# Decay attention layer followed by a gated mixture-of-experts feed-forward block

A Trainium2 kernel in raw Bass, and a series of changes to it. Each change is traced through the code, then its result is given.

The kernel runs 16 attention heads in three rotating `stage` buffers, 12 heads in a loop of four turns and the rest unrolled. `timeline` gives the order of the work units; the tensor and vector engines both walk it, with score tiles for row maxima in the three `SA` banks and tiles for the softmax in the three `SB` banks. The scalar engine takes the exponentials and rounds the split parts, `pool` and the vector engine build each head's vectors, and `sp` moves them into `stage`. After attention, `xn` is transposed through `SA`, split into `xH` and `xL`, routed and sent through eight experts. Counting semaphores such as `a_made`, `a_free`, `b_raw`, `exp_done` and `pv_used` order every exchange between engines.

## The inputs

The reference program's inputs, by name, type and shape:

~~~text
L0_attn_x: float32 [1, 2048, 128]
L0_attn_Wq: float32 [128, 128]
L0_attn_bq: float32 [128]
L0_attn_Wk: float32 [128, 128]
L0_attn_bk: float32 [128]
L0_attn_Wv: float32 [128, 128]
L0_attn_bv: float32 [128]
L0_attn_Wo: float32 [128, 128]
L0_attn_bo: float32 [128]
L0_attn_decay_params: float32 [16, 2]
L0_attn_mix_weights: float32 [16, 2]
L0_ffn_Wr: float32 [128, 8]
L0_ffn_br: float32 [8]
L0_ffn_W1: float32 [8, 128, 512]
L0_ffn_b1: float32 [8, 512]
L0_ffn_W2: float32 [8, 512, 128]
L0_ffn_b2: float32 [8, 128]
~~~

## The kernel

This version passes the check below. Parts that the changes do not touch are left out, as marked.

~~~python
from contextlib import ExitStack
import numpy as np
import concourse.bass as bass
from concourse import mybir
ALU = mybir.AluOpType
ACT = mybir.ActivationFunctionType
AX = mybir.AxisListType
F32 = mybir.dt.float32
BF16 = mybir.dt.bfloat16
F16 = mybir.dt.float16
F32R = mybir.dt.float32r
P = 128
S = 2048
E = 128
H, D, N = 16, 8, 2
T = S // P
QB = 512
NB = S // QB
BT = QB // P
X, F = 8, 512
FC = F // P
EPS = 1e-5
TOP_P = 0.8
WIDTHS = (1024, 512, 256, 128)
LV = len(WIDTHS)
V = LV + 1
ROWS = N * D
PAIRS = ((0, 0), (0, 1), (0, 2), (1, 0), (1, 1), (2, 0))
RUNS = ((0, 3), (3, 2), (5, 1))
KR = len(PAIRS) * ROWS
SH = KR + 3
ASLOTS, BSLOTS, PSLOTS = 3, 3, 6
U = 3
STEPS_IN_LOOP = 12
GROUP = 4
LAG = 3
EARLY = 1
AHEAD = 20
BUILD_ORDER = (V - 1,) + tuple(range(LV))
BUILD_LINKS = 2 + N
UNITS = T * NB
BASE_TICK, FACTOR_TICKS, HIGH_TICKS = 15, (17, 21, 23, 25), (27, 29, 31, 37, 39)
MIDDLE_TICKS, POWERS_TICK = (41, 43, 45, 47, 53), 59
MAXIMA_SUMS = 2
def block_pieces(own, other, tile):
    if own != other:
        v = 0 if own // 2 != other // 2 else 1
        return [(v, 0, QB)]
    a = tile % BT
    return [(2, 256 * (1 - a // 2), 256), (3, 128 * (a ^ 1), 128), (V - 1, 128 * a, 128)]
def key_order(block):
    diag = [BT * block + a for a in range(BT)]
    rest = [j for j in range(T) if j // BT != block]
    out = []
    for a in range(BT):
        out += [diag[a]] + rest[3 * a:3 * a + 3]
    return out
def diagonals(n):
    return sum(key_order(u // T)[u % T] // BT == u // T for u in range(n))
def build_program(nc, a, out):
    ctx = ExitStack()
    with ctx:
        def sb(name, shape, dt=F32):
            return ctx.enter_context(nc.sbuf_tensor(name, shape, dt))
        def sem(name):
            return ctx.enter_context(nc.semaphore(name))
# ... lines 67 to 98 left out
        with ExitStack() as attention:
            def attn(name, shape, dt=F32):
                return attention.enter_context(nc.sbuf_tensor(name, shape, dt))
# ... lines 102 to 119 left out
        SA = [ctx.enter_context(nc.psum_tensor(f"SA{i}", [P, QB], F32)) for i in range(ASLOTS)]
        SB = [ctx.enter_context(nc.psum_tensor(f"SB{i}", [P, QB], F32)) for i in range(BSLOTS)]
        PV = ctx.enter_context(nc.psum_tensor("PV", [P, QB], F32))
        MISC = ctx.enter_context(nc.psum_tensor("MISC", [P, QB], F32))
# ... lines 124 to 135 left out
        v_made = sem("v_made")
        v_ready = sem("v_ready")
        small = sem("small")
        small_act = sem("small_act")
# ... lines 140 to 145 left out
        xs_ready = sem("xs_ready")
        high_ready = sem("high_ready")
        rest_ready = sem("rest_ready")
        middle_ready = sem("middle_ready")
        build_chain = sem("build_chain")
        parts_ready = sem("parts_ready")
        mask_ready = sem("mask_ready")
# ... lines 153 to 162 left out
        pv_used = sem("pv_used")
        pv_out = sem("pv_out")
        pvs_free = sem("pvs_free")
        ou_step = sem("ou_step")
        rz_ready = sem("rz_ready")
        o_ready = sem("o_ready")
        nm_step = sem("nm_step")
        nmT_made = sem("nmT_made")
        nmT_ready = sem("nmT_ready")
        x1_in = sem("x1_in")
        small_in = sem("small_in")
        w1_in, w2_in = sem("w1_in"), sem("w2_in")
        oT_made, oT_ready = sem("oT_made"), sem("oT_ready")
        wo_made = sem("wo_made")
        x1_biased = sem("x1_biased")
        x1_ready = sem("x1_ready")
        rt_made = sem("rt_made")
        lg_ready = sem("lg_ready")
        rt_step, rt_act = sem("rt_step"), sem("rt_act")
        gT_made, gT_ready = sem("gT_made"), sem("gT_ready")
        g_out = sem("g_out")
        g_in = [sem(f"g_in{i}") for i in range(NB * 2)]
        x2T_ready = sem("x2T_ready")
        xL_ready = sem("xL_ready")
        w_rounded, w_split = sem("w_rounded"), sem("w_split")
        up_made = sem("up_made")
        up_out = sem("up_out")
        up_scaled = sem("up_scaled")
        h_high = sem("h_high")
        h_ready = sem("h_ready")
        h_free = sem("h_free")
        y_out, yT_made = sem("y_out"), sem("yT_made")
        y_done, stored = sem("y_done"), sem("stored")
        n_consts = 8 * 16
        class Turn:
            def __init__(self, eng, index, value):
                self.eng, self.index, self.value = eng, index, value
        def count_turns(it, per_turn, n):
            if it is None:
                return n
            it.eng.reg_add(it.value, it.index * per_turn, n)
            return it.value
        def count(it, per_head, n):
            return count_turns(it, U * per_head, n)
        def apart(eng):
            eng.sem_inc(passed, 1)
        def head(it, k):
            return k if it is None else it.index * U + k
        def gathered(it, k):
            n = 16 * 2 * len(RUNS) * NB
            return count_turns(it, n, (k // U + 1) * n)
        def shifts(it, k):
            n = 16 * LV * NB
            return count_turns(it, n, (k // U + 1) * n)
        def turns(eng, body):
            value = eng.alloc_register("wait_value")
            with eng.Fori(0, STEPS_IN_LOOP // U) as index:
                body(Turn(eng, index, value), range(U))
            body(None, range(STEPS_IN_LOOP, H))
        def builds(it, k):
            return it is not None or k + U < H
        def timeline(it, heads):
            units = [(k, n) for k in heads for n in range(UNITS)]
            seq = []
            for u in range(len(units) + LAG + 9):
                if u < len(units):
                    k, n = units[u]
                    m = n + AHEAD
                    ahead = it is not None or k + 1 + m // UNITS < H
                    seq.append(("b", k, n))
                if 1 <= u <= len(units):
                    seq.append(("shift",) + units[u - 1])
                if u < len(units):
                    if ahead:
                        seq.append(("a", k, n))
                    if n == UNITS - AHEAD + 3 and (it is not None or k + 1 < H):
                        seq.append(("maxima", k, 0))
                    if n == 12 and builds(it, k):
                        seq.append(("base", k, 0))
                if u >= LAG and u - LAG < len(units) and (u - LAG) % GROUP == GROUP - 1:
                    k, n = units[u - LAG]
                    seq.append(("pv", k, n // GROUP))
                w = u - LAG - 5
                if T <= w + 1 < len(units) + BT and (w + 1) % T < BT:
                    k, n = units[(w + 1) // T * T - 1]
                    seq.append(("sum", k, n // T * BT + (w + 1) % T))
            return seq
        def widen(ap, n):
            return ap.unsqueeze(2).broadcast_to([P, T, n])
# ... lines 252 to 254 left out
        FW = X * F
# ... lines 256 to 277 left out
        big2 = f2[:, oz:oz + T * X * X].rearrange("p (t a b) -> p t a b", a=X, b=X)
        x2T = xn[:].rearrange("p t e -> p (t e)")
        gateT = xn[:].rearrange("p t e -> p (t e)")
        free = parts[:].rearrange("p a v q -> p (a v q)").bitcast(F32)
        up = [free[:, 0:QB], free[:, QB:2 * QB], pvs[:, 0, :], pvs[:, 1, :]]
        hH, hL = ([hidden[:, part, i, :] for i in range(4)] for part in range(2))
        yT = probs[:, 2:2 + NB, :]
        def build_vectors(eng, it, k):
            hd = head(it, k)
            done = [0]
            def link(ins):
                done[0] += 1
                ins.then_inc(build_chain, 1)
                eng.wait_ge(build_chain, count(it, BUILD_LINKS, BUILD_LINKS * k + done[0]))
            if it is not None or k >= 1:
                eng.wait_ge(base_made, count(it, 1, k))
            apart(eng)
            eng.tensor_copy(wst[:], wqk[:, bass.ds(hd, 1), :]).then_inc(wst_ready, 1)
            eng.wait_ge(base_ready, count(it, 1, k + 1))
            link(eng.tensor_copy(mixh[:], mixt[:, bass.ds(hd, 1), :]))
            if it is not None or k >= 1:
                eng.wait_ge(parts_ready, count(it, V, V * k))
            apart(eng)
            eng.tensor_scalar(xs[:, V - 1, :], base[:], cols[:, 2:3], None, ALU.mult).then_inc(xs_ready, 1)
            link(eng.tensor_scalar(base[:], base[:], mixh[:, 0:1], None, ALU.mult))
            for v in range(LV):
                eng.wait_ge(fac_ready, count(it, LV, LV * k + v + 1))
                eng.tensor_tensor(xs[:, v, :], xs[:, v, :], base[:], ALU.mult).then_inc(xs_ready, 1)
            for n, v in enumerate(BUILD_ORDER):
                eng.wait_ge(high_ready, count(it, V, V * k + n + 1))
                eng.tensor_tensor(xs[:, v], xs[:, v], parts[:, 0, v], ALU.subtract).then_inc(rest_ready, 1)
            for n, v in enumerate(BUILD_ORDER):
                eng.wait_ge(middle_ready, count(it, V, V * k + n + 1))
                eng.tensor_tensor(parts[:, 2, v], xs[:, v], parts[:, 1, v], ALU.subtract)\
                    .then_inc(parts_ready, 1)
            eng.wait_ge(maske_ready, count(it, 1, k + 1))
            for n in range(N):
                apart(eng)
                link(eng.tensor_scalar(maske[:, n, :], maske[:, n, :], mixh[:, n + 1:n + 2], None, ALU.mult))
            if it is not None or k >= U:
                eng.wait_ge(pv_used, count(it, UNITS, UNITS * (k - U + 1) + PSLOTS))
            eng.tensor_tensor(masks[:, k % U, :], maske[:, 0, :], maske[:, 1, :], ALU.add).then_inc(mask_ready, 1)
            eng.tensor_copy(vh[:, k % U, :, 0:D], x1[:, :, bass.ds(hd * D, D)]).then_inc(mask_ready, 1)
        block = ctx.enter_context(nc.Block())
        @block.sync
        def _(sp):
            for i in range(NB):
# ... lines 325 to 333 left out
            for s in range(U):
                if s == U - 1:
                    sp.wait_ge(normed, T)
                sp.dma_start(stage[s][SH:P, 0], a["c_rest"][SH - KR:]).then_inc(in_rest, 16)
            def gather(it, k):
                s = k % U
                sp.wait_ge(parts_ready, count(it, V, V * (k + 1)))
                for c, n in RUNS:
                    for side in range(2):
                        for i in range(NB):
                            p0 = 2 * ROWS * i + ROWS * side
                            src = parts[p0:p0 + ROWS, 0:n, :, :] if side else \
                                parts[p0:p0 + ROWS, PAIRS[c][0]:PAIRS[c][0] + 1, :, :].broadcast_to([ROWS, n, V, QB])
                            sp.dma_start(stage[s][ROWS * c:ROWS * (c + n), side, i, :, :],
                                         src).then_inc(staged[s], 16)
            def maxima_rows(it, k):
                s = k % U
                sp.wait_ge(nmT_ready, count(it, 1, k + 1))
                apart(sp)
                for i in range(NB):
                    for v in range(LV):
                        sp.dma_start(stage[s][KR:SH, 0, i, v, :], nmT[3 * BT * i:3 * BT * (i + 1), :])\
                            .then_inc(shifted[s], 16)
            for h in range(U - 1):
                gather(None, h)
            maxima_rows(None, 0)
            gather(None, U - 1)
            def turn(it, heads):
                for k in heads:
                    if it is not None or k + 1 < H:
                        maxima_rows(it, k + 1)
                    sp.wait_ge(exp_done, count(it, UNITS, UNITS * (k + 1) + BSLOTS))
                    apart(sp)
                    if builds(it, k):
                        gather(it, k + U)
                    if it is None and k == H - U:
                        sp.wait_ge(mask_ready, 2 * H)
                        sp.dma_start(x1, a["x"].rearrange("(t p) e -> p t e", p=P)).then_inc(x1_in, 16)
                        for dst, name, s in ((wrv, "wr", small_in), (brv, "br", small_in), (b1v, "b1", small_in),
                                             (b2v, "b2", small_in), (tiev, "c_tie", small_in), (w1, "w1", w1_in),
                                             (w2, "w2", w2_in)):
                            sp.dma_start(dst, a[name]).then_inc(s, 16)
            turns(sp, turn)
# ... lines 377 to 385 left out
            for i in range(NB):
                sp.wait_ge(y_done, i + 1)
                sp.dma_start(out[QB * i:QB * (i + 1), :].rearrange("(t p) e -> p t e", p=P),
                             x1[:, BT * i:BT * (i + 1), :]).then_inc(stored, 16)
            sp.wait_ge(stored, 16 * NB)
        @block.gpsimd
        def _(pool):
            pool.memset(vh[:], 0.0).then_inc(ones_set, 1)
            pool.wait_ge(ones_set, 1)
            pool.memset(vh[:, :, :, D:D + 1], 1.0).then_inc(ones_set, 1)
            pool.sem_inc(o_ready, 1)
            pool.wait_ge(mask_ready, 2)
            for h in range(1, U):
                build_vectors(pool, None, h)
            def output(it, k):
                hd = head(it, k)
                pool.wait_ge(rz_ready, count(it, 1, k + 1))
                pool.tensor_tensor(
                    xn[:, :, bass.ds(hd * D, D)], ou[:, :, 0:D],
                    widen(rz[:], D), ALU.mult).then_inc(o_ready, 1)
            def turn(it, heads):
                for k in heads:
                    if builds(it, k):
                        build_vectors(pool, it, k + U)
                    output(it, k)
                    if it is None and k == H - 2:
                        pool.wait_ge(x1_in, 16)
                        pool.tensor_tensor(x1, x1, bvo[:, 1:2, :].broadcast_to([P, T, E]), ALU.add)\
                            .then_inc(x1_biased, 1)
            turns(pool, turn)
            for n, (whole, high, low) in enumerate(((w1, w1h, w1l), (w2, w2h, w2l))):
                pool.wait_ge(w_rounded, n + 1)
                pool.tensor_tensor(low, whole, high.bitcast(F32), ALU.subtract).then_inc(w_split, 1)
            for g in range(NB * X * FC):
                pool.wait_ge(h_high, g + 1)
                pool.tensor_tensor(hL[g % 4], up[g % 4], hH[g % 4].bitcast(F32), ALU.subtract).then_inc(h_ready, 1)
        @block.scalar
        def _(act):
            act.sem_inc(exp_done, BSLOTS)
# ... lines 425 to 431 left out
            for g in range(NB):
                act.wait_ge(transposed, g + 1)
                act.activation(xT[:, QB * g:QB * (g + 1)], (MISC, PV)[g % 2][:, :], ACT.Copy).then_inc(xT_ready, 1)
            act.wait_ge(tables, 1)
            def build(it, k):
                hd = head(it, k)
                act.wait_ge(base_made, count(it, 1, k + 1))
                if it is not None or k >= 1:
                    act.wait_ge(xs_ready, count(it, V, V * k))
                act.activation(base[:], MISC[:, :], ACT.Identity, bias=bqk[:, bass.ds(hd, 1)],
                               scale=cols[:, 0:1]).then_inc(base_ready, 1)
            def factor(it, k, v):
                if v == 0 and (it is not None or k >= 1):
                    act.wait_ge(parts_ready, count(it, V, V * k))
                act.activation(xs[:, v, :], dist[:, QB * v:QB * (v + 1)], ACT.Exp,
                               scale=dec[:, bass.ds(head(it, k), 1)]).then_inc(fac_ready, 1)
            def high(it, k, v):
                act.wait_ge(xs_ready, count(it, V, V * k + v + 1))
                if v == 0 and (it is not None or k >= 1):
                    act.wait_ge(staged[(k - 1) % U], gathered(it, k - 1))
                act.activation(parts[:, 0, BUILD_ORDER[v], :], xs[:, BUILD_ORDER[v], :], ACT.Copy)\
                    .then_inc(high_ready, 1)
            def middle(it, k, v):
                act.wait_ge(rest_ready, count(it, V, V * k + v + 1))
                act.activation(parts[:, 1, BUILD_ORDER[v], :], xs[:, BUILD_ORDER[v], :], ACT.Copy)\
                    .then_inc(middle_ready, 1)
            def powers(it, k):
                if it is not None or k >= 1:
                    act.wait_ge(mask_ready, count(it, 2, 2 * k))
                act.activation(maske[:, 0, :], absd[:], ACT.Exp, scale=dec[:, bass.ds(head(it, k) * 2 + H, 1)])
                act.activation(maske[:, 1, :], absd[:], ACT.Exp,
                               scale=dec[:, bass.ds(head(it, k) * 2 + (H + 1), 1)]).then_inc(maske_ready, 1)
            for h in range(U):
                build(None, h)
                for v in range(LV):
                    factor(None, h, v)
                for v in range(V):
                    high(None, h, v)
                for v in range(V):
                    middle(None, h, v)
                powers(None, h)
            def turn(it, heads):
                units = [(k, n) for k in heads for n in range(UNITS)]
                for u in range(0, len(units), GROUP):
                    units[u], units[u + 1] = units[u + 1], units[u]
                for u, (k, n) in enumerate(units):
                    i, r = divmod(n, T)
                    if r % GROUP == 0:
                        act.wait_ge(b_diag, count(it, T, T * k + diagonals(n) + 1))
                    else:
                        act.wait_ge(b_plain, count(it, UNITS - T, (UNITS - T) * k + n - diagonals(n) + 1))
                    if r == LAG + 1 and u > T:
                        evacuate(it, *((k, i - 1) if i else (k - 1, NB - 1)))
                    act.wait_ge(pv_used, count(it, UNITS, k * UNITS + n + 1))
                    act.activation(probs[:, (k * UNITS + n) % PSLOTS, :], SB[(k * UNITS + n) % BSLOTS][:, :],
                                   ACT.Exp).then_inc(exp_done, 1)
                    if builds(it, k):
                        if n == BASE_TICK:
                            build(it, k + U)
                        if n in FACTOR_TICKS:
                            factor(it, k + U, FACTOR_TICKS.index(n))
                        if n in HIGH_TICKS:
                            high(it, k + U, HIGH_TICKS.index(n))
                        if n in MIDDLE_TICKS:
                            middle(it, k + U, MIDDLE_TICKS.index(n))
                        if n == POWERS_TICK:
                            powers(it, k + U)
                evacuate(it, heads[-1], NB - 1)
            def evacuate(it, k, i):
                act.wait_ge(pv_used, count(it, UNITS, k * UNITS + T * (i + 1) + PSLOTS))
                act.wait_ge(pvs_free, count(it, NB, k * NB + i + 1))
                act.activation(pvs[:, i % 2, :], PV[:, :], ACT.Copy).then_inc(pv_out, 1)
            turns(act, turn)
            for g in range(NB):
                act.wait_ge(oT_made, g + 1)
                act.activation(xT[:, QB * g:QB * (g + 1)], SA[g % 2][:, :], ACT.Copy).then_inc(oT_ready, 1)
            act.wait_ge(w1_in, 16)
            act.activation(w1h, w1, ACT.Copy).then_inc(w_rounded, 1)
            act.wait_ge(bn_done, 4 * T)
            act.activation(rstd[:], mv[:, :, 1], ACT.Sqrt, bias=cols[:, 4:5]).then_inc(sqrt_done, 1)
            for g in range(NB):
                act.wait_ge(transposed, NB + g + 1)
                block = slice(QB * g, QB * (g + 1))
                act.activation(x2T[:, block], SA[g % 2][:, :], ACT.Copy).then_inc(x2T_ready, 1)
                act.wait_ge(x2T_ready, g + 1)
                act.activation(xH[:, block], x2T[:, block], ACT.Copy).then_inc(xT_ready, 1)
            act.wait_ge(rt_step, 2)
            act.activation(lg[:], lg[:], ACT.Exp).then_inc(rt_act, 1)
            act.wait_ge(w2_in, 16)
            act.activation(w2h, w2, ACT.Copy).then_inc(w_rounded, 1)
            for g in range(NB):
                act.wait_ge(gT_made, g + 1)
                act.activation(gateT[0:X, QB * g:QB * (g + 1)], SB[g % 2][0:X, :], ACT.Copy).then_inc(gT_ready, 1)
            def high_part(g):
                act.wait_ge(up_scaled, g + 1)
                if g >= 4:
                    act.wait_ge(h_free, g - 3)
                act.activation(hH[g % 4], up[g % 4], ACT.Copy).then_inc(h_high, 1)
            def y_copy(i):
                act.wait_ge(h_free, X * FC * (i + 1))
                act.activation(yT[:, i, :], (PV, MISC)[i % 2][:, :], ACT.Copy).then_inc(y_out, 1)
            for g in range(NB * X * FC):
                i, u = divmod(g, X * FC)
                e, c = divmod(u, FC)
                act.wait_ge(up_made, g + 1)
                if g >= 4:
                    act.wait_ge(h_ready, g - 3)
                act.activation(up[g % 4], SA[g % 3][:, :], ACT.Relu, bias=b1v[:, e, c:c + 1]).then_inc(up_out, 1)
                if g >= 1:
                    high_part(g - 1)
# ... lines 542 to 544 left out
            y_copy(NB - 1)
        @block.tensor
        def _(pe):
            pe.sem_inc(pv_used, PSLOTS)
            pe.sem_inc(pvs_free, 2)
            pe.wait_ge(in_c, n_consts)
            for g in range(NB):
                pe.wait_ge(normed, BT * (g + 1))
                if g >= 2:
                    pe.wait_ge(xT_ready, g - 1)
                for t in range(BT):
                    mm = pe.transpose((MISC, PV)[g % 2][:, P * t:P * (t + 1)], xn[:, BT * g + t, :], ident[:])
                mm.then_inc(transposed, 1)
            for g in range(NB):
                pe.wait_ge(xT_ready, g + 1)
                for t in range(BT):
                    c = BT * g + t
# ... lines 562 to 564 left out
            def base_product(it, k):
                pe.wait_ge(wst_ready, count(it, 1, k + 1))
                for i in range(NB):
                    mm = pe.matmul(MISC[32 * i:32 * (i + 1), :], wst[:], xT[:, QB * i:QB * (i + 1)],
                                   start=True, stop=True, skip_group_check=True)
                mm.then_inc(base_made, 1)
            pe.wait_ge(xT_ready, NB)
            base_product(None, 0)
            def rows(s, used, side, v, token, n):
                c0 = token % QB
                return stage[s][0:used, side, token // QB, v, c0:c0 + n]
            def a_unit(it, k, n):
                i, b = divmod(n, NB)
                s = k % U
                g = (k * UNITS + n)
                pe.wait_ge(a_free, count(it, UNITS, g + 1))
                bank = SA[g % ASLOTS]
                for v, c0, cn in block_pieces(i // BT, b, i):
                    mm = pe.matmul(bank[:, c0:c0 + cn], rows(s, KR, 0, v, P * i, P),
                                   rows(s, KR, 1, v, QB * b + c0, cn),
                                   start=True, stop=True, skip_group_check=True)
                mm.then_inc(a_made, 1)
            def maxima(it, k):
                pe.wait_ge(nm_step, count(it, 5, 5 * (k + 1)))
                apart(pe)
                pe.transpose(MISC[:, :].bitcast(BF16)[0:3 * T, 0:P], nmp[:].rearrange("p b a t -> p (b a t)"), identb[:])\
                  .then_inc(nmT_made, 1)
# ... lines 592 to 605 left out
            def turn(it, heads):
                for what, k, n in timeline(it, heads):
                    i, r = divmod(n, T)
                    s = k % U
                    if what == "b":
# ... lines 611 to 613 left out
                        g = k * UNITS + n
                        pe.wait_ge(exp_done, count(it, UNITS, g + (2 if (g - BSLOTS) % GROUP == 0 else 1)))
                        bank = SB[g % BSLOTS]
                        for v, c0, cn in block_pieces(j // BT, i, j):
                            used = KR if v == V - 1 else P
                            mm = pe.matmul(bank[:, c0:c0 + cn], rows(s, used, 1, v, P * j, P),
                                           rows(s, used, 0, v, QB * i + c0, cn),
                                           start=True, stop=True, skip_group_check=True)
                        mm.then_inc(b_raw if j // BT == i else b_plain, 1)
                    elif what == "shift":
                        j = key_order(i)[r]
# ... lines 625 to 676 left out
            for g in range(NB):
                pe.wait_ge(oT_ready, g + 1)
                if g >= 2:
                    pe.wait_ge(x1_ready, g - 1)
                for t in range(BT):
                    c = BT * g + t
                    mm = pe.matmul(SB[g % 2][:, P * t:P * (t + 1)], xT[:, P * c:P * (c + 1)], wo[:],
                                   start=True, stop=True, skip_group_check=True)
                mm.then_inc(wo_made, 1)
            def router_product(g):
                pe.wait_ge(x2T_ready, g + 1)
                pe.wait_ge(small_in, 16 * 5)
                for t in range(BT * g, BT * (g + 1)):
                    pe.matmul(SA[2][:, X * t:X * (t + 1)], x2T[:, P * t:P * (t + 1)], wrv,
                              start=True, stop=True, skip_group_check=True).then_inc(rt_made, 1)
            def split_product(bank, w_parts, x_parts, start, stop):
                for n, (w, x) in enumerate(((0, 0), (0, 1), (1, 0))):
                    mm = pe.matmul(bank[:, :], w_parts[w], x_parts[x],
                                   start=start and n == 0, stop=stop and n == 2, skip_group_check=True)
                return mm
            def up_product(g):
                i, u = divmod(g, X * FC)
                e, c = divmod(u, FC)
                if g == 0:
                    pe.wait_ge(w_split, 1)
                if g >= 3:
                    pe.wait_ge(up_out, g - 2)
                chunk, block = slice(P * c, P * (c + 1)), slice(QB * i, QB * (i + 1))
                split_product(SA[g % 3], (w1h[:, e, chunk], w1l[:, e, chunk]), (xH[:, block], xL[:, block]),
                              True, True).then_inc(up_made, 1)
            for g in range(NB):
                pe.wait_ge(normed, T + BT * (g + 1))
                if g >= 2:
                    pe.wait_ge(x2T_ready, g - 1)
                for t in range(BT):
                    mm = pe.transpose(SA[g % 2][:, P * t:P * (t + 1)], xn[:, BT * g + t, :], ident[:])
                mm.then_inc(transposed, 1)
                if g >= 1:
                    router_product(g - 1)
            router_product(NB - 1)
            pe.wait_ge(xL_ready, NB)
            up_product(0)
            up_product(1)
            pe.wait_ge(rt_step, RT_STEPS)
            for g in range(NB):
                if g >= 2:
# ... lines 723 to 727 left out
            def down_product(g):
# ... lines 729 to 733 left out
                if u == 0:
                    if i >= 2:
                        pe.wait_ge(y_out, i - 1)
                    pe.wait_ge(gT_ready, NB)
                    pe.matmul(bank[:, :], b2v, gateT[0:X, QB * i:QB * (i + 1)], start=True, stop=False,
# ... lines 739 to 742 left out
            def y_transposes(i):
                pe.wait_ge(y_out, i + 1)
                if i >= 2:
                    pe.wait_ge(y_done, i - 1)
                for t in range(BT):
                    mm = pe.transpose(SB[i % 2][:, P * t:P * (t + 1)], yT[:, i, P * t:P * (t + 1)], ident[:])
                mm.then_inc(yT_made, 1)
            for g in range(total + DOWN_LAG):
                if 2 <= g < total:
# ... lines 752 to 758 left out
        def _(dve):
            dve.sem_inc(a_free, ASLOTS)
            dve.sem_inc(ou_step, 1)
            def step_of(s, count, ins):
                count[0] += 1
                ins.then_inc(s, 1)
                dve.wait_ge(s, count[0])
# ... lines 766 to 786 left out
            def statistics(src, g):
                for t in range(BT * g, BT * (g + 1)):
                    dve.bn_stats(stats[:, t, :], src[:, t, :]).then_inc(bn_done, 1)
            def normalise(src, part):
                dve.wait_ge(bn_done, 2 * T * part + T)
                for t in range(T):
                    dve.bn_aggr(mv[:, t, :], stats[:, t, :]).then_inc(bn_done, 1)
                dve.wait_ge(sqrt_done, part + 1)
                dve.reciprocal(rstd[:], rstd[:]).then_inc(rstd_ready, 1)
                dve.wait_ge(rstd_ready, part + 1)
                for t in range(T):
                    dve.tensor_scalar(xn[:, t, :], src[:, t, :], mv[:, t, 0:1], rstd[:, t:t + 1],
                                      ALU.subtract, ALU.mult).then_inc(normed, 1)
            normalise(x, 0)
            dve.wait_ge(in_c, n_consts)
            dve.tensor_copy(identb[:], ident[:])
            for g in range(NB):
                dve.wait_ge(v_made, g + 1)
                bank = (SA[0], SA[1], SA[2], SB[0])[g]
                for t in range(BT):
                    ins = dve.tensor_tensor(vals[:, BT * g + t, :, :].rearrange("p h d -> p (h d)"),
                                            bank[:, P * t:P * (t + 1)], bvo[:, 0, :], ALU.add)
                ins.then_inc(v_ready, 1)
            dve.wait_ge(v_ready, NB)
            dve.wait_ge(ones_set, 2)
            build_vectors(dve, None, 0)
            def a_max(it, k, n):
                i, b = divmod(n, NB)
                g = k * UNITS + n
                bank = SA[g % ASLOTS]
                dve.wait_ge(a_made, count(it, UNITS, g + 1))
                if b == i // BT:
                    if n == 0:
                        dve.wait_ge(mask_ready, count(it, 2, 2 * (k + 1)))
                    tile = bank[:, P * (i % BT):P * (i % BT + 1)]
                    dve.tensor_tensor(tile, tile, masks[:, k % U, :], ALU.mult).then_inc(a_masked, 1)
                    dve.wait_ge(a_masked, count(it, T, k * T + i + 1))
                dve.tensor_reduce(mx[:, n:n + 1], bank[:, :], AX.X, ALU.max).then_inc(a_free, 1)
            def finish(it, k):
                c = [0]
                def link(ins):
                    c[0] += 1
                    ins.then_inc(nm_step, 1)
                    dve.wait_ge(nm_step, count(it, 5, 5 * k + c[0]))
# ... lines 831 to 834 left out
                link(dve.tensor_copy(nmp[:, :, 0, :], whole))
                link(dve.tensor_tensor(rest, whole, nmp[:, :, 0, :], ALU.subtract))
                link(dve.tensor_copy(nmp[:, :, 1, :], rest))
                link(dve.tensor_tensor(nmp[:, :, 2, :], rest, nmp[:, :, 1, :], ALU.subtract))
            def maxima_out(it, k):
                dve.wait_ge(nmT_made, count(it, 1, k + 1))
                if it is not None or k >= 1:
                    dve.wait_ge(shifted[(k - 1) % U], shifts(it, k - 1))
                dve.tensor_copy(nmT[:], MISC[:, :].bitcast(BF16)[0:3 * T, 0:P]).then_inc(nmT_ready, 1)
            def first_maxima():
                for n in range(UNITS):
                    a_max(None, 0, n)
                finish(None, 0)
                maxima_out(None, 0)
                for n in range(AHEAD):
                    a_max(None, 1, n)
            first_maxima()
            def mask(it, k, n):
                i, r = divmod(n, T)
                j = key_order(i)[r]
                if j // BT != i:
                    return
                c0 = P * (j % BT)
                tile = SB[(k * UNITS + n) % BSLOTS][:, c0:c0 + P]
                dve.wait_ge(b_raw, count(it, T, k * T + diagonals(n) + 1))
                dve.tensor_tensor(tile, tile, masks[:, k % U, :], ALU.mult).then_inc(b_masked, 1)
            def turn(it, heads):
                units = [(k, n) for k in heads for n in range(UNITS)]
                order = timeline(it, heads)
                for u in range(EARLY):
                    mask(it, *units[u])
                for what, k, n in order:
                    if what == "b":
                        u = (k - heads[0]) * UNITS + n + EARLY
                        if u < len(units):
                            mask(it, *units[u])
                    elif what == "a":
                        m = n + AHEAD
                        a_max(it, k + 1 + m // UNITS, m % UNITS)
                        if m == UNITS - 1:
                            finish(it, k + 1)
                    elif what == "maxima":
                        maxima_out(it, k + 1)
                    elif what == "sum" and n % BT == BT - 1:
                        i = n // BT
                        dve.wait_ge(pvs_free, count(it, NB, k * NB + i + 3))
                        if i == 0:
                            dve.wait_ge(o_ready, count(it, 1, k + 1))
                        dve.tensor_copy(ou[:, BT * i:BT * (i + 1), :],
                                        MISC[:, 0:BT * (D + 1)].rearrange("p (t d) -> p t d", t=BT))\
                            .then_inc(ou_step, 1)
                        if i == NB - 1:
                            dve.wait_ge(ou_step, count(it, NB, NB * (k + 1) + 1))
                            dve.reciprocal(rz[:], ou[:, :, D]).then_inc(rz_ready, 1)
            turns(dve, turn)
            dve.wait_ge(x1_biased, 1)
            for g in range(NB):
                dve.wait_ge(wo_made, g + 1)
                rows = x1[:, BT * g:BT * (g + 1), :]
                dve.tensor_tensor(rows, rows, SB[g % 2][:, :].rearrange("p (t e) -> p t e", e=E), ALU.add)\
                   .then_inc(x1_ready, 1)
                dve.wait_ge(x1_ready, g + 1)
                statistics(x1, g)
            normalise(x1, 1)
            for g in range(NB):
                block = slice(QB * g, QB * (g + 1))
                dve.wait_ge(xT_ready, NB + g + 1)
                dve.tensor_tensor(xL[:, block], x2T[:, block], xH[:, block].bitcast(F32), ALU.subtract)\
                    .then_inc(xL_ready, 1)
            c = [0]
            def link(ins):
                step_of(rt_step, c, ins)
            dve.wait_ge(rt_made, T)
            dve.wait_ge(small_in, 16 * 5)
            dve.tensor_tensor(lg[:], SA[2][:, 0:T * X].rearrange("p (t x) -> p t x", x=X),
                              brv.unsqueeze(1).broadcast_to([P, T, X]), ALU.add).then_inc(lg_ready, 1)
            dve.wait_ge(lg_ready, 1)
            link(dve.tensor_reduce(rt1, lg[:], AX.X, ALU.max))
            link(dve.tensor_tensor(lg[:], lg[:], widen(rt1, X), ALU.subtract))
            dve.wait_ge(rt_act, 1)
            link(dve.tensor_reduce(rt1, lg[:], AX.X, ALU.add))
            link(dve.reciprocal(rt2, rt1))
# ... lines 917 to 931 left out
            def add_y(i):
                dve.wait_ge(yT_made, i + 1)
                rows = x1[:, BT * i:BT * (i + 1), :]
                dve.tensor_tensor(rows, rows, SB[i % 2][:, :].rearrange("p (t e) -> p t e", e=E), ALU.add)\
                   .then_inc(y_done, 1)
            for i in range(NB):
                for u in range(X * FC):
# ... lines 939 to 949 left out
DOWN_LAG = 4
FIRST_GATES = 2
RT_STEPS = 16
def kernel(**inputs):
# ... lines 954 to 956 left out
    def everywhere(v):
        return np.broadcast_to(v, (P,) + v.shape)
    def qk_rows(q, k):
        q, k = (np.repeat(m.reshape(H, 1, D, -1), N, 1) for m in (q, k))
        return np.stack([q, k], 1).reshape(H, 2 * ROWS, -1)
    wqk = qk_rows(g["attn_Wq"], g["attn_Wk"]).transpose(2, 0, 1)
    bqk = np.tile(qk_rows(g["attn_bq"], g["attn_bk"])[:, :, 0].T, (NB, 1))
    dec = g["attn_decay_params"]
    by_row = np.tile(np.repeat(dec.T, D, 0), (2 * NB, 1))
# ... lines 966 to 977 left out
    arrays = {
# ... lines 979 to 990 left out
        "c_groups": np.tile(np.eye(2 * ROWS, D + 1, dtype=np.float32), (NB, 1)),
# ... lines 992 to 999 left out
    for name, v in arrays.items():
        feed[f"in_{name}"] = np.ascontiguousarray(v)
        aps[name] = nc.dram_tensor(f"in_{name}", v.shape, mybir.dt.from_np(v.dtype), kind="ExternalInput").ap()
    aps["scratch"] = nc.dram_tensor("scratch", (X, S), F32, kind="Internal").ap()
    out = nc.dram_tensor("out", (S, E), F32, kind="ExternalOutput").ap()
# ... lines 1005 to 1008 left out
~~~

## The check

Each version is built for the chip and then run in the instruction-level simulator with its race detector on. The run must end, and the outputs must be finite and agree with the reference within bounds. A version can fail by a data race (a PSUM bank conflict among them), a semaphore race, a deadlock, NaN or inf, wrong values, a read of memory that it has not written, or a refusal by the build. The simulator fills memory that was never written with NaN and refuses most reads of bytes that still belong to an earlier tile.

## Change 1, to the kernel above

~~~diff
--- before.py
+++ after.py
@@ -191,8 +191,7 @@
         h_high = sem("h_high")
         h_ready = sem("h_ready")
         h_free = sem("h_free")
-        y_out, yT_made = sem("y_out"), sem("yT_made")
-        y_done, stored = sem("y_done"), sem("stored")
+        y_out, yT_made, y_done, stored = sem("y_out"), sem("yT_made"), sem("y_done"), sem("stored")
         n_consts = 8 * 16
         class Turn:
             def __init__(self, eng, index, value):
@@ -229,6 +228,8 @@
                     k, n = units[u]
                     m = n + AHEAD
                     ahead = it is not None or k + 1 + m // UNITS < H
+                    if ahead:
+                        seq.append(("a", k, n))
                     seq.append(("b", k, n))
                 if 1 <= u <= len(units):
                     seq.append(("shift",) + units[u - 1])
~~~

The change adds a second place in `timeline` that appends `("a", k, n)`, ahead of `("b", k, n)`, and merges two lines of semaphore declarations into one. Two things are to be checked: whether `y_out`, `yT_made`, `y_done` and `stored` each keep a semaphore of their own, and whether the `a_made` and `a_free` counts agree with how often `a_unit` and `a_max` run per unit.

The merged line still makes four calls, `sem("y_out"), sem("yT_made"), sem("y_done"), sem("stored")`, and unpacks them into the same four names in the same order. Each name keeps a semaphore of its own.

The tensor and vector engines both walk `timeline`, which now names `"a"` twice per unit. For k = 0, n = 0 the vector engine has m = 20 and takes head 1, unit 20: g = 84, bank `SA[84 % 3]`, which is `SA[0]`. `a_unit` waits for `a_free` at 85. That count starts at `ASLOTS` = 3, so 82 finished maxima meet it, and the maximum of unit 84 is not among them.

The repeated `a_unit` waits for the same 85 and writes `SA[0]` again. The repeated `a_max` waits for `a_made` at 85, which 84 earlier products and the first product of this unit supply. So nothing orders the second product against the vector engine's read of `SA[0]`. The Trainium skill's page "PSUM — Partial Sum Buffer" says the hardware does not arbitrate two engines on one bank: a data race.

Verdict: it fails with a data race.

Result: the version failed with a data race.

~~~text
PsumBankConflict: PSUM bank conflict (core 0): DVE READ(SA0) and the earlier PE WRITE(SA0) both use PSUM bank 0, partitions 0-31, and nothing orders them: the earlier instruction is PE instruction #176 and engine DVE is only synchronized with PE instructions through #175. Two engines may not access one 2048-byte PSUM bank within the same 32-partition quadrant at the same time, reads included and whether or not their bytes overlap (here partitions 0-127 on PE and 0-127 on DVE): the bank is one single-ported RAM per partition and the hardware does not arbitrate. On trn2 the NEFF runs to completion and NRT reports TRAINIUM_NC_ERROR_TYPE_PSUM_COLLISION (NRT_EXEC_COMPLETED_WITH_ERR, code 1004), a colliding read can return corrupted data and a colliding Activation or DVE write is mostly dropped; measured for every pairing of a PE write, an Activation read or write and a DVE read or write in one block, clean across quadrants and across banks. Order the two with a semaphore wait, or put them on different banks. (neuron-cc's scheduler fences such pairs, in a pass concourse does not run; Tile serializes the accesses to each PSUM bank.)
[cut]
~~~

## Change 2, to the kernel above

This one passes the check and is taken as given; a later change starts from it.

~~~diff
--- before.py
+++ after.py
@@ -169,16 +169,12 @@
         nm_step = sem("nm_step")
         nmT_made = sem("nmT_made")
         nmT_ready = sem("nmT_ready")
-        x1_in = sem("x1_in")
-        small_in = sem("small_in")
-        w1_in, w2_in = sem("w1_in"), sem("w2_in")
+        x1_in, small_in, w1_in, w2_in = sem("x1_in"), sem("small_in"), sem("w1_in"), sem("w2_in")
         oT_made, oT_ready = sem("oT_made"), sem("oT_ready")
-        wo_made = sem("wo_made")
+        wo_made, x1_ready = sem("wo_made"), sem("x1_ready")
         x1_biased = sem("x1_biased")
-        x1_ready = sem("x1_ready")
-        rt_made = sem("rt_made")
         lg_ready = sem("lg_ready")
-        rt_step, rt_act = sem("rt_step"), sem("rt_act")
+        rt_made, rt_step, rt_act = sem("rt_made"), sem("rt_step"), sem("rt_act")
         gT_made, gT_ready = sem("gT_made"), sem("gT_ready")
         g_out = sem("g_out")
         g_in = [sem(f"g_in{i}") for i in range(NB * 2)]
~~~

## Change 3, on top of change 2

~~~diff
--- before.py
+++ after.py
@@ -37,10 +37,10 @@
 EARLY = 1
 AHEAD = 20
 BUILD_ORDER = (V - 1,) + tuple(range(LV))
-BUILD_LINKS = 2 + N
+POOL_LINKS = 2 + N
 UNITS = T * NB
-BASE_TICK, FACTOR_TICKS, HIGH_TICKS = 15, (17, 21, 23, 25), (27, 29, 31, 37, 39)
-MIDDLE_TICKS, POWERS_TICK = (41, 43, 45, 47, 53), 59
+BUILD_TICKS = (("base", (15,)), ("factor", (17, 21, 23, 25)), ("high", (27, 29, 31, 37, 39)),
+               ("middle", (41, 43, 45, 47, 53)), ("powers", (59,)))
 MAXIMA_SUMS = 2
 def block_pieces(own, other, tile):
     if own != other:
@@ -187,8 +187,7 @@
         h_high = sem("h_high")
         h_ready = sem("h_ready")
         h_free = sem("h_free")
-        y_out, yT_made = sem("y_out"), sem("yT_made")
-        y_done, stored = sem("y_done"), sem("stored")
+        y_out, yT_made, y_done, stored = sem("y_out"), sem("yT_made"), sem("y_done"), sem("stored")
         n_consts = 8 * 16
         class Turn:
             def __init__(self, eng, index, value):
@@ -225,12 +224,12 @@
                     k, n = units[u]
                     m = n + AHEAD
                     ahead = it is not None or k + 1 + m // UNITS < H
+                    if ahead:
+                        seq.append(("a", k, n))
                     seq.append(("b", k, n))
                 if 1 <= u <= len(units):
                     seq.append(("shift",) + units[u - 1])
                 if u < len(units):
-                    if ahead:
-                        seq.append(("a", k, n))
                     if n == UNITS - AHEAD + 3 and (it is not None or k + 1 < H):
                         seq.append(("maxima", k, 0))
                     if n == 12 and builds(it, k):
@@ -284,7 +283,7 @@
             def link(ins):
                 done[0] += 1
                 ins.then_inc(build_chain, 1)
-                eng.wait_ge(build_chain, count(it, BUILD_LINKS, BUILD_LINKS * k + done[0]))
+                eng.wait_ge(build_chain, count(it, POOL_LINKS, POOL_LINKS * k + done[0]))
             if it is not None or k >= 1:
                 eng.wait_ge(base_made, count(it, 1, k))
             apart(eng)
@@ -445,8 +444,7 @@
                 act.wait_ge(xs_ready, count(it, V, V * k + v + 1))
                 if v == 0 and (it is not None or k >= 1):
                     act.wait_ge(staged[(k - 1) % U], gathered(it, k - 1))
-                act.activation(parts[:, 0, BUILD_ORDER[v], :], xs[:, BUILD_ORDER[v], :], ACT.Copy)\
-                    .then_inc(high_ready, 1)
+                act.activation(parts[:, 0, BUILD_ORDER[v], :], xs[:, BUILD_ORDER[v], :], ACT.Copy).then_inc(high_ready, 1)
             def middle(it, k, v):
                 act.wait_ge(rest_ready, count(it, V, V * k + v + 1))
                 act.activation(parts[:, 1, BUILD_ORDER[v], :], xs[:, BUILD_ORDER[v], :], ACT.Copy)\
@@ -482,16 +480,12 @@
                     act.activation(probs[:, (k * UNITS + n) % PSLOTS, :], SB[(k * UNITS + n) % BSLOTS][:, :],
                                    ACT.Exp).then_inc(exp_done, 1)
                     if builds(it, k):
-                        if n == BASE_TICK:
-                            build(it, k + U)
-                        if n in FACTOR_TICKS:
-                            factor(it, k + U, FACTOR_TICKS.index(n))
-                        if n in HIGH_TICKS:
-                            high(it, k + U, HIGH_TICKS.index(n))
-                        if n in MIDDLE_TICKS:
-                            middle(it, k + U, MIDDLE_TICKS.index(n))
-                        if n == POWERS_TICK:
-                            powers(it, k + U)
+                        for task, when in BUILD_TICKS:
+                            if n in when:
+                                tasks = {"base": build, "factor": factor, "high": high, "middle": middle,
+                                         "powers": powers}
+                                which = (when.index(n),) if len(when) > 1 else ()
+                                tasks[task](it, k + U, *which)
                 evacuate(it, heads[-1], NB - 1)
             def evacuate(it, k, i):
                 act.wait_ge(pv_used, count(it, UNITS, k * UNITS + T * (i + 1) + PSLOTS))
~~~

The change moves each `"a"` entry of `timeline` ahead of `"b"`, replaces the build tick constants with a `BUILD_TICKS` table, and renames `BUILD_LINKS`. Two things are to be checked: whether `a_unit`, `a_max` and `mask` can all advance in the new order without a circle of waits, and whether the table calls each build function at its former tick with its former arguments.

Number the units of all heads by s = 64k + n. At step s the vector engine runs `a_max`, then at `"b"` calls `mask` for s + 1. `mask` acts only on multiples of four, 4q, where `key_order` puts the diagonal tiles. To raise `b_raw` for 4q the tensor engine must first issue the `a_unit` of step 4q, with g = 4q + 84, which waits for `a_free` at 4q + 85. Maxima through step 4q - 1 are done, so the count is 3 + 4q + 84 = 4q + 87. The `"b"` waits for `exp_done` at 4q + 1, or 4q - 2 exponentials beyond `BSLOTS`. These end with units 4q - 3 and 4q - 4, and the latter was masked at step 4q - 5. No wait points back at the parked `mask`.

`BUILD_TICKS` holds the old ticks 15; 17 to 25; 27 to 39; 41 to 53; 59. One-entry rows pass no index, which suits `build` and `powers`; the others pass `when.index(n)`, giving 0 to 3 or 0 to 4. `POOL_LINKS` is still 2 + N = 4, matching the four `link` calls per head.

Verdict: it passes the check.

Result: the version passed the check.

## Change 4, on top of change 3

~~~diff
--- before.py
+++ after.py
@@ -224,12 +224,12 @@
                     k, n = units[u]
                     m = n + AHEAD
                     ahead = it is not None or k + 1 + m // UNITS < H
-                    if ahead:
-                        seq.append(("a", k, n))
                     seq.append(("b", k, n))
                 if 1 <= u <= len(units):
                     seq.append(("shift",) + units[u - 1])
                 if u < len(units):
+                    if ahead:
+                        seq.append(("a", k, n))
                     if n == UNITS - AHEAD + 3 and (it is not None or k + 1 < H):
                         seq.append(("maxima", k, 0))
                     if n == 12 and builds(it, k):
@@ -349,10 +349,9 @@
                     for v in range(LV):
                         sp.dma_start(stage[s][KR:SH, 0, i, v, :], nmT[3 * BT * i:3 * BT * (i + 1), :])\
                             .then_inc(shifted[s], 16)
-            for h in range(U - 1):
+            for h in range(U):
                 gather(None, h)
             maxima_rows(None, 0)
-            gather(None, U - 1)
             def turn(it, heads):
                 for k in heads:
                     if it is not None or k + 1 < H:
~~~

The change puts the `"a"` entry of `timeline` back after `"shift"`, and issues all `U` initial gathers before `maxima_rows(None, 0)`. Two things are to be checked: whether `parts_ready` reaches the count for `gather(None, U - 1)` without needing head 0's maxima rows in `stage`, and whether the waits on `a_free`, `b_raw` and `exp_done` can all be met in the restored order.

`gather(None, U - 1)` waits for `parts_ready` at V * 3 = 15, five from `dve` for head 0 and ten from `pool` for heads 1 and 2. For head 2, `base_product` waits on `wst_ready`, `build` on `base_made` and `xs_ready`, `factor` on `parts_ready` at 10, and `high` on `staged[1]`, which the gather issued just before supplies. The maxima rows are rows `KR:SH`, 96 to 98, while `a_unit` reads `rows(s, KR, ...)`, rows 0 to 95. So head 2 is built without head 0's maxima rows, and `maxima_rows(None, 0)` merely follows on the queue.

With s = 64k + n, the vector engine calls `mask` for diagonal unit 4q at step 4q - 1, before that step's `a_max`. The tensor engine must pass the `a_unit` of step 4q - 1, g = 4q + 83, which needs `a_free` at 4q + 84. Maxima through step 4q - 2 make it 3 + 4q + 83 = 4q + 86. The `"b"` of 4q needs 4q - 2 exponentials, ending with units 4q - 3 and 4q - 4, and 4q - 4 was masked at step 4q - 5. Every wait is met.

Verdict: it passes the check.

Result: the version passed the check.

## Change 5, on top of change 3

~~~diff
--- before.py
+++ after.py
@@ -34,7 +34,7 @@
 STEPS_IN_LOOP = 12
 GROUP = 4
 LAG = 3
-EARLY = 1
+EARLY = 2
 AHEAD = 20
 BUILD_ORDER = (V - 1,) + tuple(range(LV))
 POOL_LINKS = 2 + N
@@ -889,12 +889,12 @@
             for g in range(NB):
                 block = slice(QB * g, QB * (g + 1))
                 dve.wait_ge(xT_ready, NB + g + 1)
-                dve.tensor_tensor(xL[:, block], x2T[:, block], xH[:, block].bitcast(F32), ALU.subtract)\
+                dve.tensor_tensor(xL[:, block], SA[g % 2][:, :], xH[:, block].bitcast(F32), ALU.subtract)\
                     .then_inc(xL_ready, 1)
             c = [0]
             def link(ins):
                 step_of(rt_step, c, ins)
-            dve.wait_ge(rt_made, T)
+            dve.wait_ge(rt_made, 1)
             dve.wait_ge(small_in, 16 * 5)
             dve.tensor_tensor(lg[:], SA[2][:, 0:T * X].rearrange("p (t x) -> p t x", x=X),
                               brv.unsqueeze(1).broadcast_to([P, T, X]), ALU.add).then_inc(lg_ready, 1)
~~~

The change sets `EARLY` to 2, computes `xL` from `SA[g % 2]` instead of `x2T`, and lowers the wait on `rt_made` from `T` to 1. Two things are to be checked: whether every router product in `SA[2]` is complete before `lg` is computed, and whether `SA[g % 2]` keeps block `g` until the subtraction into `xL` has read it.

`router_product` raises `rt_made` once per tile, 16 times in all. The last subtraction's wait, `xT_ready` at 8, follows the transposes of block 3, which stand between `router_product(1)` and `router_product(2)`. The Trainium skill's page "TensorE: Matmul & The Clock Gate" has matmuls complete in program order, so tiles 0 to 7 are in `SA[2]`. Tiles 8 to 15 are not ordered before `lg` by a wait for 1. This is a fault, but the vector engine issues its four `xL` subtractions before `lg`, so the other place is met first.

For block 0 the scalar engine copies `SA[0]` to `x2T`, raising `x2T_ready` to 1, and then rounds `x2T` to `xH`, raising `xT_ready` to 5. The subtraction for block 0 waits for that 5 and now reads `SA[0]`.

The tensor engine refills `SA[0]` for g = 2 after `normed` at 28 and `x2T_ready` at 1. Neither count includes the subtraction. The four transposes of block 2 therefore write `SA[0]` unordered against the vector engine's read, a data race on that bank.

Verdict: it fails with a data race.

Result: the version failed with a data race.

~~~text
PsumBankConflict: PSUM bank conflict (core 0): DVE READ(SA0) and the earlier PE WRITE(SA0) both use PSUM bank 0, partitions 0-31, and nothing orders them: the earlier instruction is PE instruction #4768 and engine DVE is only synchronized with PE instructions through #4756. Two engines may not access one 2048-byte PSUM bank within the same 32-partition quadrant at the same time, reads included and whether or not their bytes overlap (here partitions 0-127 on PE and 0-127 on DVE): the bank is one single-ported RAM per partition and the hardware does not arbitrate. On trn2 the NEFF runs to completion and NRT reports TRAINIUM_NC_ERROR_TYPE_PSUM_COLLISION (NRT_EXEC_COMPLETED_WITH_ERR, code 1004), a colliding read can return corrupted data and a colliding Activation or DVE write is mostly dropped; measured for every pairing of a PE write, an Activation read or write and a DVE read or write in one block, clean across quadrants and across banks. Order the two with a semaphore wait, or put them on different banks. (neuron-cc's scheduler fences such pairs, in a pass concourse does not run; Tile serializes the accesses to each PSUM bank.)
[cut]
~~~

## Change 6, on top of change 3

~~~diff
--- before.py
+++ after.py
@@ -224,12 +224,12 @@
                     k, n = units[u]
                     m = n + AHEAD
                     ahead = it is not None or k + 1 + m // UNITS < H
-                    if ahead:
-                        seq.append(("a", k, n))
                     seq.append(("b", k, n))
                 if 1 <= u <= len(units):
                     seq.append(("shift",) + units[u - 1])
                 if u < len(units):
+                    if ahead:
+                        seq.append(("a", k, n))
                     if n == UNITS - AHEAD + 3 and (it is not None or k + 1 < H):
                         seq.append(("maxima", k, 0))
                     if n == 12 and builds(it, k):
@@ -349,10 +349,9 @@
                     for v in range(LV):
                         sp.dma_start(stage[s][KR:SH, 0, i, v, :], nmT[3 * BT * i:3 * BT * (i + 1), :])\
                             .then_inc(shifted[s], 16)
-            for h in range(U - 1):
+            for h in range(U):
                 gather(None, h)
             maxima_rows(None, 0)
-            gather(None, U - 1)
             def turn(it, heads):
                 for k in heads:
                     if it is not None or k + 1 < H:
@@ -501,10 +500,8 @@
             act.activation(rstd[:], mv[:, :, 1], ACT.Sqrt, bias=cols[:, 4:5]).then_inc(sqrt_done, 1)
             for g in range(NB):
                 act.wait_ge(transposed, NB + g + 1)
-                block = slice(QB * g, QB * (g + 1))
-                act.activation(x2T[:, block], SA[g % 2][:, :], ACT.Copy).then_inc(x2T_ready, 1)
-                act.wait_ge(x2T_ready, g + 1)
-                act.activation(xH[:, block], x2T[:, block], ACT.Copy).then_inc(xT_ready, 1)
+                act.activation(xH[:, QB * g:QB * (g + 1)], SA[g % 2][:, :], ACT.Copy).then_inc(xT_ready, 1)
+                act.activation(x2T[:, QB * g:QB * (g + 1)], SA[g % 2][:, :], ACT.Copy).then_inc(x2T_ready, 1)
             act.wait_ge(rt_step, 2)
             act.activation(lg[:], lg[:], ACT.Exp).then_inc(rt_act, 1)
             act.wait_ge(w2_in, 16)
@@ -697,6 +694,7 @@
             for g in range(NB):
                 pe.wait_ge(normed, T + BT * (g + 1))
                 if g >= 2:
+                    pe.wait_ge(xL_ready, g - 1)
                     pe.wait_ge(x2T_ready, g - 1)
                 for t in range(BT):
                     mm = pe.transpose(SA[g % 2][:, P * t:P * (t + 1)], xn[:, BT * g + t, :], ident[:])
@@ -889,7 +887,7 @@
             for g in range(NB):
                 block = slice(QB * g, QB * (g + 1))
                 dve.wait_ge(xT_ready, NB + g + 1)
-                dve.tensor_tensor(xL[:, block], x2T[:, block], xH[:, block].bitcast(F32), ALU.subtract)\
+                dve.tensor_tensor(xL[:, block], SA[g % 2][:, :], xH[:, block].bitcast(F32), ALU.subtract)\
                     .then_inc(xL_ready, 1)
             c = [0]
             def link(ins):
~~~

The change fills `xH`, `x2T` and `xL` from `SA[g % 2]`, adds a wait on `xL_ready` before the bank's reuse, and moves the `"a"` entry and the last initial gather. Two things are to be checked: whether `SA[g % 2]` is refilled only after all three reads, and whether the scalar engine's `x2T` copy and the vector engine's `xL` subtraction may read that bank without mutual ordering.

Before the transposes of block g the tensor engine waits for `xL_ready` and `x2T_ready` at g - 1. Block 2 thus follows the first subtraction and the first `x2T` copy. That subtraction waits for `xT_ready` at 5, raised by the first `xH` copy, so the third read is behind it as well. The refill of `SA[g % 2]` comes after all three reads.

Among the reads themselves, the scalar engine now issues `act.activation(xH[:, QB * g:QB * (g + 1)], SA[g % 2][:, :], ACT.Copy).then_inc(xT_ready, 1)` first and the `x2T` copy from the same bank second. For block 0 the first copy brings `xT_ready` to 5, and that alone releases `dve.tensor_tensor(xL[:, block], SA[g % 2][:, :], ...)`. The scalar engine then goes on to its second read of `SA[0]`, raising `x2T_ready`, a count this subtraction does not wait for.

Both engines read all 128 partitions of `SA[0]` with no order between them. The Trainium skill's page "PSUM — Partial Sum Buffer" counts two reads by different engines in one bank and quadrant as a collision, so this is a data race.

Verdict: it fails with a data race.

Result: the version failed with a data race.

~~~text
PsumBankConflict: PSUM bank conflict (core 0): DVE READ(SA0) and the earlier Activation READ(SA0) both use PSUM bank 0, partitions 0-31, and nothing orders them: the earlier instruction is Activation instruction #1375 and engine DVE is only synchronized with Activation instructions through #1374. Two engines may not access one 2048-byte PSUM bank within the same 32-partition quadrant at the same time, reads included and whether or not their bytes overlap (here partitions 0-127 on Activation and 0-127 on DVE): the bank is one single-ported RAM per partition and the hardware does not arbitrate. On trn2 the NEFF runs to completion and NRT reports TRAINIUM_NC_ERROR_TYPE_PSUM_COLLISION (NRT_EXEC_COMPLETED_WITH_ERR, code 1004), a colliding read can return corrupted data and a colliding Activation or DVE write is mostly dropped; measured for every pairing of a PE write, an Activation read or write and a DVE read or write in one block, clean across quadrants and across banks. Order the two with a semaphore wait, or put them on different banks. (neuron-cc's scheduler fences such pairs, in a pass concourse does not run; Tile serializes the accesses to each PSUM bank.)
[cut]
~~~

## Change 7, on top of change 3

~~~diff
--- before.py
+++ after.py
@@ -224,12 +224,12 @@
                     k, n = units[u]
                     m = n + AHEAD
                     ahead = it is not None or k + 1 + m // UNITS < H
-                    if ahead:
-                        seq.append(("a", k, n))
                     seq.append(("b", k, n))
                 if 1 <= u <= len(units):
                     seq.append(("shift",) + units[u - 1])
                 if u < len(units):
+                    if ahead:
+                        seq.append(("a", k, n))
                     if n == UNITS - AHEAD + 3 and (it is not None or k + 1 < H):
                         seq.append(("maxima", k, 0))
                     if n == 12 and builds(it, k):
@@ -349,10 +349,9 @@
                     for v in range(LV):
                         sp.dma_start(stage[s][KR:SH, 0, i, v, :], nmT[3 * BT * i:3 * BT * (i + 1), :])\
                             .then_inc(shifted[s], 16)
-            for h in range(U - 1):
+            for h in range(U):
                 gather(None, h)
             maxima_rows(None, 0)
-            gather(None, U - 1)
             def turn(it, heads):
                 for k in heads:
                     if it is not None or k + 1 < H:
@@ -797,9 +796,6 @@
                     ins = dve.tensor_tensor(vals[:, BT * g + t, :, :].rearrange("p h d -> p (h d)"),
                                             bank[:, P * t:P * (t + 1)], bvo[:, 0, :], ALU.add)
                 ins.then_inc(v_ready, 1)
-            dve.wait_ge(v_ready, NB)
-            dve.wait_ge(ones_set, 2)
-            build_vectors(dve, None, 0)
             def a_max(it, k, n):
                 i, b = divmod(n, NB)
                 g = k * UNITS + n
~~~

The change removes the vector engine's `build_vectors(dve, None, 0)` and the two waits before it, and moves the `"a"` entry of `timeline` and the last initial gather. Two things are to be checked: whether some engine writes `wst`, `xs` and `parts` for head 0, and whether `mask_ready` reaches the 2 that `pool` awaits before building heads 1 and 2.

Head 0's vectors start with `eng.tensor_copy(wst[:], wqk[:, bass.ds(hd, 1), :]).then_inc(wst_ready, 1)` in `build_vectors`. The remaining calls are `pool`'s, over `range(1, U)` and for k + U, so they begin at head 1. The tensor engine's `base_product(None, 0)` waits for `wst_ready` at 1 before it fills `MISC` and raises `base_made`. The scalar engine's `build(None, 0)` waits for `base_made` at 1, and its `factor`, `high` and `middle` for that head, which write `xs` and `parts`, stand behind it in the same queue.

`mask_ready` is raised by the last two instructions of `build_vectors`, two per head. `pool` runs `pool.wait_ge(mask_ready, 2)` ahead of its first call, with the count at 0. The increments it awaits lie in calls behind its own wait.

The circle closes: `pool` waits on `mask_ready` and so never raises `wst_ready`, the tensor engine waits on `wst_ready`, and the scalar engine waits on `base_made`. `sp` stands at `parts_ready` 5 in its first gather, and the vector engine at `a_made` 1. The kernel deadlocks.

Verdict: it deadlocks.

Result: the version deadlocked.

~~~text
DeadlockException: Deadlock detected!
simulate(): machine quiescent with 33 timeline(s) still parked — deadlock:
  core 0 I-11747: parked on DeviceAcquire { device: Engine { engine: Activation, component: WAIT_STAGE }, role: OTHER, parts: DeviceParts { mask: 65535, mode: 0 } }
  core 0 I-1207: parked on SemWait { wait: SyncWait { sync_type: semaphore, id: 121, ant_name: Some("base_made"), wait_mode: sem_ge_imm, wait_value: Some(1), wait_reg: None }, receive_overhead_ns: 8 }
  core 0 I-1208: parked on DeviceAcquire { device: Engine { engine: Activation, component: WAIT_STAGE }, role: OTHER, parts: DeviceParts { mask: 65535, mode: 0 } }
  core 0 I-1209: parked on DeviceAcquire { device: Engine { engine: Activation, component: WAIT_STAGE }, role: OTHER, parts: DeviceParts { mask: 65535, mode: 0 } }
[cut]
~~~

## Change 8, on top of change 3

~~~diff
--- before.py
+++ after.py
@@ -224,12 +224,12 @@
                     k, n = units[u]
                     m = n + AHEAD
                     ahead = it is not None or k + 1 + m // UNITS < H
-                    if ahead:
-                        seq.append(("a", k, n))
                     seq.append(("b", k, n))
                 if 1 <= u <= len(units):
                     seq.append(("shift",) + units[u - 1])
                 if u < len(units):
+                    if ahead:
+                        seq.append(("a", k, n))
                     if n == UNITS - AHEAD + 3 and (it is not None or k + 1 < H):
                         seq.append(("maxima", k, 0))
                     if n == 12 and builds(it, k):
@@ -349,10 +349,9 @@
                     for v in range(LV):
                         sp.dma_start(stage[s][KR:SH, 0, i, v, :], nmT[3 * BT * i:3 * BT * (i + 1), :])\
                             .then_inc(shifted[s], 16)
-            for h in range(U - 1):
+            for h in range(U):
                 gather(None, h)
             maxima_rows(None, 0)
-            gather(None, U - 1)
             def turn(it, heads):
                 for k in heads:
                     if it is not None or k + 1 < H:
@@ -697,6 +696,7 @@
             for g in range(NB):
                 pe.wait_ge(normed, T + BT * (g + 1))
                 if g >= 2:
+                    pe.wait_ge(xL_ready, g - 1)
                     pe.wait_ge(x2T_ready, g - 1)
                 for t in range(BT):
                     mm = pe.transpose(SA[g % 2][:, P * t:P * (t + 1)], xn[:, BT * g + t, :], ident[:])
@@ -889,7 +889,7 @@
             for g in range(NB):
                 block = slice(QB * g, QB * (g + 1))
                 dve.wait_ge(xT_ready, NB + g + 1)
-                dve.tensor_tensor(xL[:, block], x2T[:, block], xH[:, block].bitcast(F32), ALU.subtract)\
+                dve.tensor_tensor(xL[:, block], SA[g % 2][:, :], xH[:, block].bitcast(F32), ALU.subtract)\
                     .then_inc(xL_ready, 1)
             c = [0]
             def link(ins):
~~~

The change computes `xL` from `SA[g % 2]` instead of `x2T`, adds a wait on `xL_ready` to the transposes, and moves the `"a"` entry and the last initial gather. Two things are to be checked: whether `SA[g % 2]` holds block `g` until both `x2T` and `xL` have been computed from it, and whether `gather(None, U - 1)` can finish before `maxima_rows(None, 0)` is issued.

For block g the scalar engine copies `SA[g % 2]` to `x2T`, waits for `x2T_ready` at g + 1, and only then rounds `x2T`, in SBUF, into `xH`, raising `xT_ready` to NB + g + 1. The subtraction waits for that count, so its read of the bank follows the scalar engine's finished read. The transposes of block g + 2, the bank's next writers, wait for `xL_ready` and `x2T_ready` at g + 1, which cover both reads. `up_product(0)` and `up_product(1)` reuse `SA[0]` and `SA[1]` after `xL_ready` at NB. The bank keeps block g long enough, and its two readers never overlap.

`gather(None, U - 1)` waits for `parts_ready` at 15, five per head. Head 2's chain runs through `wst_ready`, `base_made`, `xs_ready`, `parts_ready` at 10 and `staged[1]`, which the preceding gather raises. The maxima rows are rows 96 to 98 of `stage`, and `a_unit` reads only the `KR` = 96 rows below them. The last gather therefore needs nothing from `maxima_rows(None, 0)`, and its wait is met while those rows are still to come.

Verdict: it passes the check.

Result: the version passed the check.
